# A change to a kernel

A Trainium2 kernel in raw Bass. Each change is traced through the code before it is run; then its result is given, and at the end why.

## The inputs

The reference program's inputs, by name, type and shape:

~~~text
L0_attn_a_x: float32 [4, 1024, 512]
L0_attn_a_Wqkv: float32 [512, 1536]
L0_attn_a_bqkv: float32 [1536]
L0_attn_a_Wo: float32 [512, 512]
L0_attn_a_bo: float32 [512]
L0_attn_b_W_in: float32 [5152, 512]
L0_attn_b_conv_w: float32 [4608, 1, 4]
L0_attn_b_conv_b: float32 [4608]
L0_attn_b_z_bias: float32 [512]
L0_attn_b_D: float32 [32]
L0_attn_b_W_out: float32 [512, 512]
L0_ffn_Wr: float32 [512, 8]
L0_ffn_br: float32 [8]
L0_ffn_Wd: float32 [8, 512, 16]
L0_ffn_bd: float32 [8, 16]
L0_ffn_Wu: float32 [8, 16, 512]
L0_ffn_bu: float32 [8, 512]
~~~

## The kernel

This version passes the check below. Parts that the changes do not touch are left out, as marked.

~~~python
from contextlib import ExitStack
import concourse.bass as bass
from concourse import mybir
F32 = mybir.dt.float32
F32R = mybir.dt.float32r
BF16 = mybir.dt.bfloat16
ALU = mybir.AluOpType
ACT = mybir.ActivationFunctionType
AX = mybir.AxisListType
P = 128
NB = 4
L = 1024
D = 512
TT = L // P
HALF = TT // 2
KT = D // P
HB = 512
HEADS, HS = 16, 32
GROUPS = HEADS * HS // P
# ... lines 20 to 32 stand in the diff
    return c, s, t0, (c + 1) * HB - t0
FIRST_OF = (0, 2, 1, 3)
ROW_BUFS = 4
# ... lines 36 to 39 left out
def first_at(ch):
    return FIRST_OF.index(ch) + 1
NEG = -1.0e30
STACK = 3 * HS
# ... lines 44 to 52 left out
TAPS = 4
# ... lines 54 to 64 left out
        self.sem, self.per = sem, per
    def wait(self, eng, n, k):
        eng.wait_ge(self.sem, n * self.per + (k + 1))
class Chain:
    def __init__(self, eng, sem, per, n):
        self.eng, self.sem, self.per, self.n, self.k = eng, sem, per, n, 0
# ... lines 71 to 73 left out
    def wait(self):
        self.eng.wait_ge(self.sem, self.n * self.per + self.k)
# ... lines 76 to 85 left out
def hybrid_layer(nc, x, Wqkv, bqkv, Wo, bo, W_in, conv_w, conv_b, z_bias, Dskip, W_out,
                 Wr, br, Wd, bd, Wu, bu, out):
    with ExitStack() as ctx:
        def sb(name, shape, dt=F32, at=ctx):
            return at.enter_context(nc.sbuf_tensor(name, shape, dt))
        def sem(name):
            return ctx.enter_context(nc.semaphore(name))
        def signal(name, per):
            return Signal(sem(name), per)
# ... lines 95 to 99 left out
        X = sb("X", [P, TT, D])
# ... lines 101 to 115 left out
        identb = sb("identb", [P, P], BF16)
        mask_ts = sb("mask_ts", [P, P], BF16)
        mask_st = sb("mask_st", [P, P], BF16)
        tri = sb("tri", [P, P])
        after = sb("after", [P, P], F32R)
        onesr = sb("onesr", [P, P], F32R)
        ones = sb("ones", [P, P])
        before = sb("before", [P, E, E])
        halfs = sb("halfs", [P, TT])
        headof = sb("headof", [P, 2])
        bqk = sb("bqk", [P, 2 * GROUPS])
# ... lines 127 to 140 left out
        xh = sb("xh", [P, 2, D])
        sl = [sb(f"sl{i}", [CROWS, P], F32R) for i in range(2)]
        ps = ctx.enter_context(nc.psum_tensor("ps", [P, 8, HB], F32))
# ... lines 144 to 152 left out
        s_pre_st = sem("s_pre_st")
# ... lines 154 to 159 left out
        s_tick = sem("s_tick")
# ... lines 161 to 166 left out
        wv_hi = signal("wv_hi", KT)
        wv_lo = signal("wv_lo", 1)
        s_wo = sem("s_wo")
        s_wout = sem("s_wout")
        wout_hi = signal("wout_hi", 1)
        wout_lo = signal("wout_lo", 1)
        ln_var = signal("ln_var", 2)
        ln_rstd = signal("ln_rstd", 2)
        ln_xh = signal("ln_xh", TT)
        ln_tp = signal("ln_tp", TT)
        ln_hi = signal("ln_hi", TT)
        ln_lo = signal("ln_lo", TT)
        v_pe = signal("v_pe", TT)
        v_done = signal("v_done", TT)
        w_pe = signal("w_pe", TT)
        w_add = signal("w_add", TT)
        s_qkw = sem("s_qkw")
        qkw_hi = signal("qkw_hi", 1)
        qkw_lo = signal("qkw_lo", 1)
# ... lines 186 to 192 stand in the diff
        a_max = signal("a_max", 16)
        m_pe = signal("m_pe", 1)
        m_act = signal("m_act", 1)
        st_pe = signal("st_pe", 12)
        ex = signal("ex", 12)
# ... lines 198 to 204 stand in the diff
        g_exp = signal("g_exp", 2)
        g_w = signal("g_w", 2)
        t_pe = signal("t_pe", TT)
        t_act = signal("t_act", TT)
        u_pe = signal("u_pe", TT)
        u_add = signal("u_add", TT)
        al_pe = signal("al_pe", TT)
        al_dve = signal("al_dve", TT)
        sp_act = signal("sp_act", 3)
        a_dve = signal("a_dve", 1)
        dc_pe = signal("dc_pe", 1)
        dc_act = signal("dc_act", 1)
        xzw_hi = signal("xzw_hi", 2 * KT)
        xzw_lo = signal("xzw_lo", 2 * KT)
        s_xz = [sem(f"s_xz{i}") for i in range(2)]
        xz_pe = signal("xz_pe", 8)
        xz_act = signal("xz_act", 8)
        xz_dve = signal("xz_dve", 4)
        xt_pe = signal("xt_pe", KT)
        xt_act = signal("xt_act", KT)
        bcw_hi = signal("bcw_hi", 1)
        bcw_lo = signal("bcw_lo", 1)
        s_bc = [sem(f"s_bc{i}") for i in range(2)]
        cp_pool = signal("cp_pool", 1)
        bc_pe = signal("bc_pe", 2)
        bc_act = signal("bc_act", 2)
        bc_dve = signal("bc_dve", 2)
        xd_pool = signal("xd_pool", 1)
# ... lines 233 to 242 left out
        xp_pool = signal("xp_pool", 1)
        sel_pool = signal("sel_pool", 4)
        st_pool = signal("st_pool", 1)
# ... lines 246 to 267 left out
        s_gate = sem("s_gate")
        s_kone = sem("s_kone")
        s_bias = sem("s_bias")
# ... lines 271 to 281 stand in the diff
        def start(eng, name):
            for s in SIGNALS_OF[name]:
                eng.sem_inc(s.sem, 1)
        with ExitStack() as c:
            tiles = sb("tiles", [P, 2, KT, KT * P], at=c)
# ... lines 287 to 292 left out
            stair = sb("stair", [STAIRS, P], at=c)
            sb("pre_room2", [P, 1392], at=c)
            grid = sb("grid", [CROWS, 2 * L], at=c)
# ... lines 296 to 320 stand in the diff
            ge_ = sb("ge_", [P, TT, E], at=c)
            gex = sb("gex", [P, TT, E], at=c)
            gsum = sb("gsum", [P, TT], at=c)
# ... lines 324 to 335 left out
        with ExitStack() as c:
# ... lines 337 to 361 left out
            LM = sb("LM", [P, 4, HB], at=c)
            sg = [sb(f"sg{i}", [CROWS, 2 * L], F32R, at=c) for i in range(2)]
# ... lines 364 to 370 left out
            Sc = dS[:, :, :].rearrange("p a t -> p (a t)").rearrange("p (q c) -> p q c", c=NC)
            SB_ = sb("SB", [P, NC, 2, HD], at=c)
            y1 = sb("y1", [P, 2, P], at=c)
# ... lines 374 to 389 stand in the diff
                sp.dma_start(dst, src, allow_slow_non_contiguous=True).then_inc(s, 16)
            sp.sem_inc(s_ysave, 64)
            def load_rows(n):
# ... lines 393 to 396 left out
            def group_weights(g):
                for w in range(2):
                    sp.dma_start(win_raw[:, 0, w, 1],
                                 Wqkv[:, bass.ds(g * P + w * D, P)].rearrange("(k p) n -> p k n", p=P)).then_inc(s_qkw, 16)
# ... lines 401 to 434 left out
            sp.dma_start(bu3[2 * E:3 * E, :].bitcast(F32), bul[2 * E:3 * E, :].bitcast(F32)).then_inc(s_pre_st, 16)
            sp.wait_ge(s_grid_pool, 6)
            sp.dma_start(grid_dram, grid[:, :]).then_inc(s_pre_st, 16)
            sp.wait_ge(s_pre_act, KT)
            sp.dma_start(wout_dram, wo[:, :, :].rearrange("p k n -> p (k n)")).then_inc(s_pre_st, 16)
# ... lines 440 to 443 left out
            sp.wait_ge(s_pre_st, 16 * 3)
            for t in range(TT):
                sp.sem_inc(s_out[t], 16)
            for end in (False, True):
# ... lines 448 to 475 stand in the diff
                    def pair_weights(j, par, w):
                        sp.dma_start(raw[:, par, w].rearrange("p k n -> p (k n)"),
                                     in_dram[bass.ds(j + (KT + w * PAIRS), 1)].rearrange("a p f -> p (a f)")).then_inc(s_bc[par], 16)
                    def store_decays():
                        cm_low.wait(sp, b, 1)
                        for c4 in range(4):
                            for h in range(2):
                                rows_ = slice(c4 * NH + h * PAIRS, c4 * NH + (h + 1) * PAIRS)
# ... lines 484 to 577 left out
        def _(pe):
# ... lines 579 to 624 left out
            def experts(n, f):
# ... lines 626 to 633 left out
                for t in range(TT + 1):
                    if t < TT:
                        if t % HALF == 0:
                            g_w.wait(pe, f, t // HALF + 1)
                        if t >= 2:
                            t_act.wait(pe, f, t - 1)
                        pe.transpose(ps[:, t % 2, 0:P], hg[:, t, :], ident[:, :])
                        pe.transpose(ps[0:3 * E, t % 2, P:2 * P], w3[:, t, :].bitcast(F32), ident[:, :]).then_inc(t_pe.sem, 1)
                    if t >= 1:
                        q = t - 1
                        t_act.wait(pe, f, q + 1)
                        if q >= 4:
# ... lines 646 to 652 stand in the diff
                for t in range(4):
                    for k in range(KT - 1):
                        part(t, k)
# ... lines 656 to 661 stand in the diff
                        i = part(t, k)
                    i.then_inc(w_pe.sem, 1)
                w_add.wait(pe, n, TT - 2)
            with pe.Fori(0, NB) as b:
                def value_part(t, k):
                    if k == 0:
                        if t == 0:
                            wv_lo.wait(pe, b, 1)
                        elif 2 <= t < 4:
                            v_done.wait(pe, b, t - 1)
                        elif t >= 4:
                            pj_lo.wait(pe, b * 4, first_at(t - 4))
                    tok = slice(t * P, (t + 1) * P)
# ... lines 675 to 678 left out
                def values(t):
                    ln_lo.wait(pe, b * 4, t + 1)
                    for k in range(KT):
                        value_part(t, k)
                def project(g, ch, first=False):
                    w, c = ch // 2, ch % 2
                    if ch == 0:
                        qkw_lo.wait(pe, b * 4 + g, 1)
                    elif not first:
                        pj_lo.wait(pe, b * 4 + g, ch)
                    cols = slice(c * HB, (c + 1) * HB)
                    for k in range(KT):
# ... lines 691 to 731 stand in the diff
                    if s == 0:
# ... lines 733 to 744 stand in the diff
                values(0)
                turn(b * 4, 2)
                values(1)
                for t in range(3, 6):
                    turn(b * 4, t)
                ln_lo.wait(pe, b * 4, 4)
                project(0, 0, True)
                turn(b * 4, 6)
                project(0, 2, True)
                turn(b * 4, 7)
                values(2)
                ln_lo.wait(pe, b * 4, TT)
                project(0, 1, True)
                project(0, 3, True)
                values(3)
                values(4)
                v_done.wait(pe, b, 4)
# ... lines 762 to 805 stand in the diff
                    return slice((c % 4) * 32, (c % 4 + 1) * 32), slice((c // 4) * P, (c // 4 + 1) * P)
                def decay_logits(t, tok):
# ... lines 808 to 821 left out
                def sums():
                    cm_dve.wait(pe, b, 1)
                    for k, src in enumerate((a_1, a_2)):
                        for c in range(NC):
                            rows_, cols = quarter(c)
# ... lines 827 to 957 left out
        def _(act):
# ... lines 959 to 982 left out
            def experts(n, f, meanwhile=None):
                def exponentials(h):
                    hs = slice(h * HALF, (h + 1) * HALF)
                    g_in.wait(act, f, h + 1)
                    act.activation(gex[:, hs, :], ge_[:, hs, :], ACT.Exp).then_inc(g_exp.sem, 1)
# ... lines 988 to 1000 left out
            def group_hi(n):
                act.wait_ge(s_qkw, n * 32 + 32)
                act.copy(win[:, 0, :, 0], win_raw[:, 0, :, 1]).then_inc(qkw_hi.sem, 1)
# ... lines 1004 to 1010 left out
            def value_hi(n):
                act.wait_ge(s_wv, n * 16 + 16)
                for k in range(KT):
                    act.copy(wv[:, 0, k, :], wv_raw[:, 1, k, :]).then_inc(wv_hi.sem, 1)
            value_hi(0)
            group_hi(0)
            with act.Fori(0, NB) as b:
                def project_hi(g, ch, first):
                    w, c = ch // 2, ch % 2
                    if ch == 0 and not first:
                        for i in range(2):
                            for hh in range(2):
                                act.wait_ge(s_stack[i][hh], (b * 4 + g) * 96)
# ... lines 1024 to 1036 stand in the diff
                project_hi(0, 2, True)
                turn(b * 4, (7,))
# ... lines 1039 to 1061 stand in the diff
                    act.wait_ge(s_xz[t % 2], (b * 4 + (t // 2 + 1)) * 16)
                    act.copy(win[:, t % 2, 0, 0], win_raw[:, t % 2, 0, 1]).then_inc(xzw_hi.sem, 1)
                for t in range(2):
# ... lines 1065 to 1067 left out
                act.activation(a_abs[:, :, :], a_raw[:, :, :], ACT.Abs).then_inc(sp_act.sem, 1)
                sp_act.wait(act, b, 1)
                act.activation(a_abs[:, :, :], a_abs[:, :, :], ACT.Exp, scale=-1.0).then_inc(sp_act.sem, 1)
                sp_act.wait(act, b, 2)
                act.activation(a_abs[:, :, :], a_abs[:, :, :], ACT.Ln, bias=1.0).then_inc(sp_act.sem, 1)
                def wide(bank):
                    return ps[:, bank:bank + 2, :].rearrange("p a c -> p (a c)")
# ... lines 1075 to 1078 left out
                for t in range(2 * KT):
# ... lines 1080 to 1084 left out
                    if t % 2:
                        act.activation(xT[:, m, :], wide(XZ_BANK[t]), ACT.Identity, scale=conv[:, m, TAPS - 1:TAPS],
                                       bias=conv[:, m, TAPS:TAPS + 1]).then_inc(xz_act.sem, 1)
# ... lines 1088 to 1103 left out
                def tap(n, par, w):
# ... lines 1105 to 1107 left out
                    act.activation((Bt, Ct)[w][:, par, :], wide(2 * w), ACT.Identity, scale=cpt[:, par, w, TAPS - 1:TAPS],
                                   bias=cpt[:, par, w, TAPS:TAPS + 1]).then_inc(bc_act.sem, 1)
# ... lines 1110 to 1150 left out
        def _(dve):
# ... lines 1152 to 1266 left out
            def wide(bank):
                return ps[:, bank:bank + 2, :].rearrange("p a c -> p (a c)")
# ... lines 1269 to 1290 left out
            with dve.Fori(0, NB) as b:
                def value(t):
# ... lines 1293 to 1295 left out
                    v_pe.wait(dve, b, t + 1)
                    dve.tensor_tensor(V[:, t, :], ps[:, value_bank(t), :], bvb[:, :], ALU.add).then_inc(v_done.sem, 1)
                def project_lo(g, ch, first):
                    w, c = ch // 2, ch % 2
# ... lines 1300 to 1306 stand in the diff
                        value(t)
                    elif t == 4:
                        project_lo(0, 0, True)
                    elif t == 5:
                        project_lo(0, 2, True)
                    elif t == 6:
                        value(2)
                by_tile(b * 4, behind, lambda: loaded(b, TT - 1), XN)
                project_lo(0, 1, True)
# ... lines 1316 to 1359 stand in the diff
                def decay_logit(t):
                    al_pe.wait(dve, b, t + 1)
                    dve.tensor_copy(a_raw[:, t, :], ps[:, 2 + t % 2, 0:NH]).then_inc(al_dve.sem, 1)
                dve.wait_ge(s_late, 16 * LATE)
                by_tile(b * 4 + 2, decay_logit, lambda: u_add.wait(dve, b * 2, TT), X)
                decay_logit(TT - 1)
                sp_act.wait(dve, b, 3)
                dve.tensor_scalar(a_raw[:, :, :], a_raw[:, :, :], 0.0, -1.0, ALU.max, ALU.mult).then_inc(s_ma, 1)
# ... lines 1368 to 1399 left out
                def conv_tap(n, par, w, k):
# ... lines 1401 to 1404 left out
                    dst, at = (Bt, Ct)[w], TAPS - 1 - k
# ... lines 1406 to 1474 left out
        def _(pool):
# ... lines 1476 to 1519 left out
            def until(sig, n, k):
                sig.wait(pool, n, k)
                pool.sem_inc(s_tick, 1)
# ... lines 1523 to 1529 left out
            def group_lo(n):
                until(qkw_hi, n, 1)
                lo_in_place(win[:, 0, :, 0], win[:, 0, :, 1], win_raw[:, 0, :, 1]).then_inc(qkw_lo.sem, 1)
            def value_lo(n):
                for k in range(KT):
                    until(wv_hi, n, k + 1)
                    i = lo_in_place(wv[:, 0, k, :], wv[:, 1, k, :], wv_raw[:, 1, k, :])
                i.then_inc(wv_lo.sem, 1)
            inverse_roots(0, (0,))
            value_lo(0)
            group_lo(0)
            with pool.Fori(0, NB) as b:
# ... lines 1542 to 1561 stand in the diff
                        pool.sem_inc(s_tick, 1)
                        i = pool.tensor_tensor(X[:, t, :], XN[:, t, :], bob[:, :], ALU.add)
# ... lines 1564 to 1589 stand in the diff
                for t in range(2 * KT):
                    until(xzw_hi, b, t + 1)
                    lo_in_place(win[:, t % 2, 0, 0], win[:, t % 2, 0, 1], win_raw[:, t % 2, 0, 1]).then_inc(xzw_lo.sem, 1)
                until(bcw_hi, b * PAIRS, 1)
                lo_in_place(win[:, 0, :, 0], win[:, 0, :, 1], raw[:, 0]).then_inc(bcw_lo.sem, 1)
                pool.memset(XP[:, :, :, :, :], 0.0)
                pool.memset(SB_[:, :, :, :], 0.0)
                until(dc_act, b, 1)
                pool.memset(etot[:, 0, :], 0.0).then_inc(s_zero, 1)
                pool.wait_ge(s_zero, b + 1)
                pool.sem_inc(s_tick, 1)
# ... lines 1601 to 1663 left out
~~~

## The check

Each version is built for the chip and then run in the instruction-level simulator with its race detector on. The run must end, and the outputs must be finite and agree with the reference within bounds. A version can fail by a data race, a semaphore race, a deadlock, NaN or inf, wrong values, a read of memory that it has not written, or a refusal by the build. The simulator fills memory that was never written with NaN and refuses most reads of bytes that still belong to an earlier tile.

## Change 1, to the kernel above

~~~diff
--- before.py
+++ after.py
@@ -20,13 +20,26 @@
 SCALE = float(HS) ** -0.5
 ORDER = [(0, 0), (0, 3), (0, 2), (0, 1), (1, 0), (1, 7), (1, 6), (1, 5), (1, 4), (1, 1), (1, 2), (1, 3)]
 UNITS = len(ORDER)
-SCORE_BANK = [2, 4, 2] + [4] * 7 + [2, 4]
-BANK_FREE = [-1, 0, 1, 2, 4, 5, 6, 7, 8, 9, 3, 10]
-AHEAD = {2: (0, 1, 2, 3), 3: (4, 5), 4: (6, 7), 5: (8, 9, 10, 11), 6: (12, 13), 7: (14, 15)}
-TURN_AT = 9
-PROJECT_AT = (4, 6, 8, 10)
-MAX_BANK = [0, 1, 2, 3, 0, 2, 0, 2]
-MAX_FREE = [-1, -1, 0, 0, 2, 4, 5, 6]
+SESSIONS = 5
+WEIGHED = [(0, 1), (2, 3), (4, 5), (6, 7), (8, 9, 10, 11)]
+MAX_GROUPS = [[(0, 7, 0)], [(0, 6, 0), (0, 0, 896)], [(0, 5, 0), (0, 1, 768)], [(0, 4, 0), (0, 2, 640)], [(0, 3, 0), (1, 3, 512)],
+              [(1, 4, 0), (1, 2, 640)], [(1, 5, 0), (1, 1, 768)], [(1, 6, 0), (1, 0, 896)], [(1, 7, 0)]]
+FILLING = [(0, 1), (2, 3), (4, 5), (6, 7), (8,)]
+FIRST_MAX_AT = [0, 512, 1024, 1536, 0, 1024, 0, 1024]
+FIRST_MAX_FREE = [-1, -1, 0, 0, 2, 4, 5, 6]
+HOMES = 5
+def home(pair, hh):
+    return (2 * pair + hh) % HOMES
+def mrow_parts(pair):
+    return 1 if home(pair, 0) + 1 == home(pair, 1) else 2
+def mrow_count(pair):
+    return sum(mrow_parts(q) for q in range(pair % 2, pair + 1, 2))
+MROWS = mrow_count(6)
+assert MROWS == mrow_count(7)
+QUARTERS = [[[(1, 0, 3), (1, 1, 0)], [(1, 1, 1)], [(1, 1, 2)], [(1, 1, 3)], []],
+            [[], [], [(0, 0, 0)], [(0, 0, 1)], [(0, 0, 2)]]]
+def score_bank(u):
+    return 2 + u % 2 * 2
 def span(u):
     c, s = ORDER[u]
     t0 = max(c * HB, s * P)
@@ -186,7 +199,6 @@
         pj = signal("pj", 4)
         pj_hi = signal("pj_hi", 4)
         pj_lo = signal("pj_lo", 4)
-        vg_done = signal("vg_done", 1)
         s_stack = [[sem(f"s_stack{i}_{hh}") for hh in range(2)] for i in range(2)]
         s_mrow = [sem(f"s_mrow{i}") for i in range(2)]
         a_pe = signal("a_pe", 16)
@@ -198,7 +210,7 @@
         pv = signal("pv", 12)
         o_copied = signal("o_copied", 2)
         o_rec = signal("o_rec", 2)
-        o_scaled = signal("o_scaled", 2)
+        o_scaled = [signal(f"o_scaled{c}", 1) for c in range(2)]
         z_pe = signal("z_pe", TT)
         z_dve = signal("z_dve", TT)
         g_in = signal("g_in", 2)
@@ -271,11 +283,11 @@
         s_zero = sem("s_zero")
         gate = signal("gate", KT)
         SIGNALS_OF = {
-            "vector": [wout_lo, bcw_lo, ln_var, ln_xh, ln_lo, v_done, w_add, pj_lo, a_max, o_copied, o_rec, z_dve, g_in, g_w, u_add,
+            "vector": [wout_lo, bcw_lo, ln_var, ln_xh, ln_lo, v_done, w_add, pj_lo, a_max, o_rec, z_dve, g_in, g_w, u_add,
                        al_dve, a_dve, cm_dve, cm_low, ed_in, xz_dve, bc_dve, scan, m_dve, y_mid, y_dve, gate],
-            "scalar": [wout_hi, wv_hi, qkw_hi, xzw_hi, bcw_hi, ln_hi, pj_hi, m_act, ex, g_exp, t_act, sp_act, dc_act, xz_act, xt_act, bc_act,
+            "scalar": [o_copied, wout_hi, wv_hi, qkw_hi, xzw_hi, bcw_hi, ln_hi, pj_hi, m_act, ex, g_exp, t_act, sp_act, dc_act, xz_act, xt_act, bc_act,
                        bt_act, cm_act, ed_act, ds_act, dt_act, seg_act],
-            "gpsimd": [wv_lo, qkw_lo, xzw_lo, ln_rstd, vg_done, o_scaled, cp_pool, xd_pool, xp_pool, sel_pool, st_pool],
+            "gpsimd": [wv_lo, qkw_lo, xzw_lo, ln_rstd, *o_scaled, cp_pool, xd_pool, xp_pool, sel_pool, st_pool],
             "tensor": [ln_tp, v_pe, w_pe, pj, a_pe, m_pe, st_pe, pv, z_pe, t_pe, u_pe, al_pe, dc_pe,
                        xz_pe, xt_pe, bc_pe, bt_pe, cm_pe, ds_pe, dt_pe, seg_pe, g_pe, yb_pe, ya_pe],
         }
@@ -296,25 +308,22 @@
             rows = [X[:, i * KT:(i + 1) * KT, :] for i in range(2)] + [more_rows[:, i] for i in range(2)]
         with ExitStack() as c:
             V = sb("V", [P, TT, D], at=c)
-            VG = sb("VG", [P, TT, P], at=c)
+            EV = [[None, None], [None, None]]
+            EV[0][0] = sb("EV00", [P, L], F32R, at=c)
             with ExitStack() as c2:
                 XN = sb("XN", [P, TT, D], at=c2)
             OT = sb("OT", [P, GROUPS, L], at=c)
-            def head_rows(i):
-                return [sb(f"{name}{i}", [STACK + 1, 2, L], F32R, at=c) for name in ("QS", "KS")]
             with ExitStack() as c2:
                 wv_raw = sb("wv_raw", [P, 2, KT, D], at=c2)
             with ExitStack() as c2:
                 wv = sb("wv", [P, 2, KT, D], F32R, at=c2)
-            second = head_rows(1)
-            rows_of = [head_rows(0), second]
-            QS, KS = ([rows_of[i][w] for i in range(2)] for w in range(2))
-            EV = [[sb(f"EV{w}{i}", [P, L], F32R, at=c) for i in range(2)] for w in range(2)]
-            PR = sb("PR", [P, 2, 2, HB], at=c)
+            PR = sb("PR", [P, 4, 2, HB], at=c)
+            EV[0][1] = sb("EV01", [P, L], F32R, at=c)
+            EV[1] = [sb(f"EV1{i}", [P, L], F32R, at=c) for i in range(2)]
+            QS = sb("QS", [STACK + 1, HOMES, L], F32R, at=c)
+            KS = sb("KS", [STACK + 1, HOMES, L], F32R, at=c)
             mneg = sb("mneg", [P, 2, TT], at=c)
             mrow = sb("mrow", [2 * TT, P], F32R, at=c)
-            OS = sb("OS", [P, HB], at=c)
-            rec = sb("rec", [P, HB], at=c)
         with ExitStack() as c:
             zf = sb("zf", [P, TT, ZC], at=c)
             gmx = sb("gmx", [P, TT], at=c)
@@ -374,16 +383,16 @@
             dec = sb("dec", [P, NC, NH], at=c)
             etot = sb("etot", [P, NC, NH], at=c)
         yt = xh[:, :, :].rearrange("p a d -> p (a d)")
+        den = xh
         block = ctx.enter_context(nc.Block())
         LOADS = 16
         LATE = 34
-        def stack(eng, hf, which=(0, 1)):
-            for hh in range(2):
-                j = 2 * hf + hh
-                for w in which:
-                    for r, part in enumerate(((0, 1, 0), (0, 0, 1))[w]):
-                        eng.dma_start((QS, KS)[w][hf][r * HS:(r + 1) * HS, hh, :].bitcast(F32),
-                                      EV[w][part][j * HS:(j + 1) * HS, :].bitcast(F32)).then_inc(s_stack[hf][hh], 16)
+        def stack(eng, pair, hh, which=(0, 1)):
+            j = (2 * pair + hh) % 4
+            for w in which:
+                for r, part in enumerate(((0, 1, 0), (0, 0, 1))[w]):
+                    eng.dma_start((QS, KS)[w][r * HS:(r + 1) * HS, home(pair, hh), :].bitcast(F32),
+                                  EV[w][part][j * HS:(j + 1) * HS, :].bitcast(F32)).then_inc(s_stack[pair % 2][hh], 16)
         @block.sync
         def _(sp):
             def load(dst, src, s=s_load):
@@ -448,28 +457,28 @@
                 with (sp.Fori(0, NB - 1) if not end else ExitStack()) as b_:
                     b = NB - 1 if end else b_
                     sp.dma_start(wo[:, :, :], Wo.rearrange("(k p) n -> p k n", p=P)).then_inc(s_wo, 16)
-                    def maxima(g, hf):
-                        m_act.wait(sp, b * 8 + g * 2 + hf, 1)
-                        sp.dma_start(QS[hf][STACK:STACK + 1, :, :].bitcast(F32), mrow[:, :].bitcast(F32)).then_inc(s_mrow[hf], 16)
                     pj_lo.wait(sp, b * 4, first_at(1))
-                    stack(sp, 0, (0,))
-                    maxima(0, 0)
-                    for last in (False, True):
-                        with (sp.Fori(0, GROUPS - 1) if not last else ExitStack()) as i:
-                            g = GROUPS - 1 if last else i
-                            if not last:
-                                pj.wait(sp, b * 4 + g, 4)
-                                sp.sem_inc(s_tick, 1)
-                                group_weights(g + 1)
-                            v_pe.wait(sp, b, TT)
-                            st_pe.wait(sp, b * 8 + g * 2, 0)
-                            stack(sp, 1)
-                            maxima(g, 1)
-                            if not last:
-                                pj_lo.wait(sp, b * 4 + g + 1, 4)
-                                st_pe.wait(sp, b * 8 + g * 2 + 1, 0)
-                                stack(sp, 0)
-                                maxima(g + 1, 0)
+                    for hh in range(2):
+                        stack(sp, 0, hh, (0,))
+                    pj.wait(sp, b * 4, 4)
+                    for hh in range(2):
+                        sp.wait_ge(s_stack[0][hh], b * (4 * 96) + 96)
+                    sp.sem_inc(s_tick, 1)
+                    group_weights(1)
+                    for hh in range(2):
+                        stack(sp, 1, hh)
+                    for g in range(GROUPS - 1):
+                        pj_lo.wait(sp, b * 4 + g + 1, 4)
+                        stack(sp, 2 * g + 2, 0)
+                        st_pe.wait(sp, b * 8 + g * 2 + 1, 0)
+                        stack(sp, 2 * g + 2, 1)
+                        if g < GROUPS - 2:
+                            pj.wait(sp, b * 4 + g + 1, 4)
+                            sp.sem_inc(s_tick, 1)
+                            group_weights(g + 2)
+                        stack(sp, 2 * g + 3, 0)
+                        st_pe.wait(sp, b * 8 + g * 2 + 2, 0)
+                        stack(sp, 2 * g + 3, 1)
                     def xz_weights(t):
                         r = (0 if t % 2 else Z_TILE) + t // 2
                         sp.dma_start(win_raw[:, t % 2, 0, 1].rearrange("p k n -> p (k n)"), in_dram[r]).then_inc(s_xz[t % 2], 16)
@@ -646,7 +655,7 @@
                             u_add.wait(pe, f, q - 3)
                         pe.matmul(ps[:, 4 + q % 4, :], hgT[:, q % 2, :], wu[:, :], start=True, stop=False)
                         pe.matmul(ps[:, 4 + q % 4, :], w3T[:, q % 2, :], bu3[:, :], start=False, stop=True).then_inc(u_pe.sem, 1)
-            def row_product(product, n, ready_before, ready):
+            def row_product(product, n, ready_before, ready, ready_later=lambda: None):
                 def part(t, k):
                     return product(ps[:, t % 4, :], k, t * P, k == 0, k == KT - 1)
                 ready_before()
@@ -656,6 +665,7 @@
                 ready()
                 for t in range(4):
                     part(t, KT - 1).then_inc(w_pe.sem, 1)
+                ready_later()
                 for t in range(4, TT):
                     w_add.wait(pe, n, t - 3)
                     for k in range(KT):
@@ -691,41 +701,59 @@
                         i = three(ps[:, 4 + ch if first else 7, :], win[:, 0, w, 0, k, :], win[:, 0, w, 1, k, :],
                                   uh[:, k, cols], ul[:, k, cols], k == 0, k == KT - 1)
                     i.then_inc(pj.sem, 1)
-                def scores_a(p, slot, occ, t16):
+                flat = ps[:, 0:4, :].rearrange("p a c -> p (a c)")
+                def scores_a(pair, tiles):
+                    begun = set()
+                    def first_of(at):
+                        new = at // HB not in begun
+                        begun.add(at // HB)
+                        return new
+                    for hh, t, off in tiles:
+                        at = off + t * P
+                        pe.matmul(flat[:, at:at + P], identb[:, :], mask_ts[:, :], start=first_of(at), stop=False, skip_group_check=True)
+                    for hh, t, off in tiles:
+                        n = (t + 1) * P
+                        for c in range(0, n, HB):
+                            m = min(HB, n - c)
+                            i = pe.matmul(flat[:, off + c:off + c + m], QS[0:STACK, home(pair, hh), t * P:(t + 1) * P],
+                                          KS[0:STACK, home(pair, hh), c:c + m], start=first_of(off + c), stop=True, skip_group_check=True)
+                        i.then_inc(a_pe.sem, 1)
+                def first_scores_a(p, t16):
                     hh, t = t16 // TT, t16 % TT
                     if t == 0:
-                        pe.wait_ge(s_stack[slot][hh], occ * 96 + 96)
-                    free = MAX_FREE[t] + hh * TT
+                        pe.wait_ge(s_stack[0][hh], b * 4 * 96 + 96)
+                    free = FIRST_MAX_FREE[t] + hh * TT
                     if free > 0:
                         a_max.wait(pe, p, free)
-                    b0 = MAX_BANK[t]
-                    n = (t + 1) * P
-                    for c in range(0, n, HB):
-                        m = min(HB, n - c)
-                        diag = c + m == n
-                        i = pe.matmul(ps[:, b0 + c // HB, 0:m], QS[slot][0:STACK, hh, t * P:(t + 1) * P],
-                                      KS[slot][0:STACK, hh, c:c + m], start=True, stop=not diag)
-                        if diag:
-                            i = pe.matmul(ps[:, b0 + c // HB, m - P:m], identb[:, :], mask_ts[:, :], start=False, stop=True)
-                    i.then_inc(a_pe.sem, 1)
+                    scores_a(0, [(hh, t, FIRST_MAX_AT[t])])
+                def group_scores_a(p, pair, j):
+                    tiles = MAX_GROUPS[j]
+                    if j in (0, 4):
+                        pe.wait_ge(s_stack[pair % 2][j // 4], (b * 4 + pair // 2) * 96 + 96)
+                    if j:
+                        a_max.wait(pe, p, sum(len(x) for x in MAX_GROUPS[:j]))
+                    scores_a(pair, tiles)
                 def turn_maxima(p):
                     a_max.wait(pe, p, 16)
                     pe.transpose(ps[0:2 * TT, 0, 0:P], mneg[:, :, :].rearrange("p h t -> p (h t)"), ident[:, :]).then_inc(m_pe.sem, 1)
-                def scores_b(p, slot, occ, u):
-                    c, s, t0, n = span(u)
-                    if u == 0:
-                        pe.wait_ge(s_mrow[slot], occ * 16 + 16)
-                        if slot == 1:
-                            pe.wait_ge(s_kone, b * 2 + 2)
-                    ex.wait(pe, p, BANK_FREE[u])
-                    diag = s * P >= c * HB
-                    for hh in range(2):
-                        i = pe.matmul(ps[:, SCORE_BANK[u] + hh, 0:n], KS[slot][:, hh, s * P:(s + 1) * P],
-                                      QS[slot][:, hh, t0:t0 + n], start=True, stop=not diag)
-                        if diag:
-                            i = pe.matmul(ps[:, SCORE_BANK[u] + hh, 0:P], identb[:, :], mask_st[:, :], start=False, stop=True)
-                    i.then_inc(st_pe.sem, 1)
-                def weigh(p, hf, u):
+                def scores_b(p, pair, units):
+                    for u in units:
+                        c, s, t0, n = span(u)
+                        if u == 0:
+                            pe.wait_ge(s_mrow[pair % 2], b * (MROWS * 16) + mrow_count(pair) * 16)
+                            if pair == 1:
+                                pe.wait_ge(s_kone, b * 2 + 2)
+                        ex.wait(pe, p, max(u - 1, 0))
+                        if s * P >= c * HB:
+                            for hh in range(2):
+                                pe.matmul(ps[:, score_bank(u) + hh, 0:P], identb[:, :], mask_st[:, :], start=True, stop=False, skip_group_check=True)
+                    for u in units:
+                        c, s, t0, n = span(u)
+                        for hh in range(2):
+                            i = pe.matmul(ps[:, score_bank(u) + hh, 0:n], KS[:, home(pair, hh), s * P:(s + 1) * P],
+                                          QS[:, home(pair, hh), t0:t0 + n], start=s * P < c * HB, stop=True, skip_group_check=True)
+                        i.then_inc(st_pe.sem, 1)
+                def weigh(p, g, hf, u):
                     c, s, t0, n = span(u)
                     at = t0 - c * HB
                     ex.wait(pe, p, u + 1)
@@ -733,12 +761,12 @@
                         o_copied.wait(pe, p, c)
                     last = u == UNITS - 1 or ORDER[u + 1][0] != c
                     for hh in range(2):
-                        h = (2 * hf + hh) * HS
+                        h = g * P + (2 * hf + hh) * HS
                         o, r = hf * 64 + hh * HS, (1 - hf) * 64 + hh * HS
-                        pe.matmul(ps[o:o + HS, 6, at:at + n], VG[:, s, h:h + HS],
-                                  PR[:, u % 2, hh, 0:n], start=(s == 0), stop=last)
+                        pe.matmul(ps[o:o + HS, 6, at:at + n], V[:, s, h:h + HS],
+                                  PR[:, u % 4, hh, 0:n], start=(s == 0), stop=last)
                         i = pe.matmul(ps[r:r + HS, 6, at:at + n], ones[:, 0:HS],
-                                      PR[:, u % 2, hh, 0:n], start=(s == 0), stop=last)
+                                      PR[:, u % 4, hh, 0:n], start=(s == 0), stop=last)
                     i.then_inc(pv.sem, 1)
                 turn(b * 4, 0)
                 turn(b * 4, 1)
@@ -762,44 +790,43 @@
                 for t16 in range(16):
                     if t16 in BETWEEN:
                         value_part(*BETWEEN[t16])
-                    scores_a(b * 8, 0, b * 4, t16)
+                    first_scores_a(b * 8, t16)
                 for k in range(2):
                     value_part(7, k)
                 turn_maxima(b * 8)
                 for k in range(2, KT):
                     value_part(7, k)
                 pe.wait_ge(s_kone, b * 2 + 1)
-                scores_b(b * 8, 0, b * 4, 0)
+                scores_b(b * 8, 0, (0,))
+                v_done.wait(pe, b, 6)
+                scores_b(b * 8, 0, (1,))
                 v_done.wait(pe, b, TT)
                 pe.sem_inc(s_tick, 1)
-                for last in (False, True):
-                    with (pe.Fori(0, GROUPS - 1) if not last else ExitStack()) as i_:
-                        g = GROUPS - 1 if last else i_
-                        for hf in range(2):
-                            p = b * 8 + g * 2 + hf
-                            occ = b * 4 + g
-                            ahead = not (last and hf)
-                            for u in range(UNITS):
-                                if u == TURN_AT and ahead:
-                                    turn_maxima(p + 1)
-                                if u < UNITS - 1:
-                                    scores_b(p, hf, occ, u + 1)
-                                elif ahead:
-                                    scores_b(p + 1, 1 - hf, occ + hf, 0)
-                                if u == 0:
-                                    vg_done.wait(pe, p, 1)
-                                weigh(p, hf, u)
-                                if ahead:
-                                    for t16 in AHEAD.get(u, ()):
-                                        if t16 == 2:
-                                            ex.wait(pe, p, 3)
-                                        scores_a(p + 1, 1 - hf, occ + hf, t16)
-                                if hf == 0 and not last and u in PROJECT_AT:
-                                    project(g + 1, PROJECT_AT.index(u))
+                for g in range(GROUPS):
+                    for hf in range(2):
+                        p = b * 8 + g * 2 + hf
+                        pair = g * 2 + hf
+                        ahead = (g, hf) != (GROUPS - 1, 1)
+                        for k in range(SESSIONS):
+                            if ahead:
+                                group_scores_a(p + 1, pair + 1, FILLING[k][0])
+                            scores_b(p, pair, (2 * k + 2, 2 * k + 3))
+                            if hf == 0 and g < GROUPS - 1 and k < 4:
+                                project(g + 1, k)
+                            if ahead:
+                                for j in FILLING[k][1:]:
+                                    group_scores_a(p + 1, pair + 1, j)
+                            if k == SESSIONS - 1 and ahead:
+                                turn_maxima(p + 1)
+                            for u in WEIGHED[k]:
+                                weigh(p, g, hf, u)
+                        if ahead:
+                            scores_b(p + 1, pair + 1, (0, 1))
                 pe.wait_ge(s_wo, b * 16 + 16)
                 row_product(lambda dst, k, t0, first, end:
                             pe.matmul(dst, OT[:, k, t0:t0 + P], wo[:, k, :], start=first, stop=end),
-                            b * 2, lambda: o_scaled.wait(pe, b * 8 + 5, 2), lambda: o_scaled.wait(pe, b * 8 + 7, 2))
+                            b * 2, lambda: o_scaled[0].wait(pe, b * 4 + 2, 1), lambda: o_scaled[0].wait(pe, b * 4 + 3, 1),
+                            lambda: o_scaled[1].wait(pe, b * 4 + 3, 1))
                 pe.wait_ge(s_pre_st, 16 * 3)
                 experts(b * 4 + 1, b * 2)
                 def quarter(c):
@@ -1024,13 +1051,19 @@
                     pj.wait(act, b * 4 + g, first_at(ch) if first else ch + 1)
                     act.sem_inc(s_tick, 1)
                     act.activation(EV[w][0][:, c * HB:(c + 1) * HB], ps[:, 4 + ch if first else 7, :], ACT.Identity,
-                                   bias=bqk[:, w * GROUPS:w * GROUPS + 1] if first else
-                                   bqk[:, bass.ds(g + w * GROUPS, 1)]).then_inc(pj_hi.sem, 1)
-                def maxima(p, prev_slot, prev_occ):
+                                   bias=bqk[:, g + w * GROUPS:g + w * GROUPS + 1]).then_inc(pj_hi.sem, 1)
+                def maxima(p, pair):
                     m_pe.wait(act, p, 1)
-                    if prev_slot is not None:
-                        act.wait_ge(s_mrow[prev_slot], prev_occ * 16 + 16)
+                    if pair > 0:
+                        act.wait_ge(s_mrow[1 - pair % 2], b * (MROWS * 16) + mrow_count(pair - 1) * 16)
                     act.copy(mrow[:, :], ps[0:2 * TT, 0, 0:P]).then_inc(m_act.sem, 1)
+                    m_act.wait(act, p, 1)
+                    first = home(pair, 0)
+                    if mrow_parts(pair) == 1:
+                        act.dma_start(QS[STACK:STACK + 1, first:first + 2, :].bitcast(F32), mrow[:, :].bitcast(F32)).then_inc(s_mrow[pair % 2], 16)
+                    else:
+                        for hh in range(2):
+                            act.dma_start(QS[STACK:STACK + 1, home(pair, hh), :].bitcast(F32), mrow[hh * TT:(hh + 1) * TT, :].bitcast(F32)).then_inc(s_mrow[pair % 2], 16)
                 turn(b * 4, range(6))
                 project_hi(0, 0, True)
                 turn(b * 4, (6,))
@@ -1039,23 +1072,43 @@
                 project_hi(0, 1, True)
                 project_hi(0, 3, True)
                 pj_lo.wait(act, b * 4, 4)
-                stack(act, 0, (1,))
-                maxima(b * 8, None, None)
-                for last in (False, True):
-                    with (act.Fori(0, GROUPS - 1) if not last else ExitStack()) as i_:
-                        g = GROUPS - 1 if last else i_
-                        for hf in range(2):
-                            p = b * 8 + g * 2 + hf
-                            for u in range(UNITS):
-                                n = span(u)[3]
-                                st_pe.wait(act, p, u + 1)
-                                act.activation(PR[:, u % 2, :, 0:n], ps[:, SCORE_BANK[u]:SCORE_BANK[u] + 2, 0:n], ACT.Exp, scale=SCALE).then_inc(ex.sem, 1)
-                                if u == TURN_AT and not (last and hf):
-                                    maxima(p + 1, hf, b * 4 + g)
-                                if hf == 0 and not last and u == 1:
-                                    group_hi(b * 4 + g + 1)
-                                if hf == 0 and not last and u - 1 in PROJECT_AT:
-                                    project_hi(g + 1, PROJECT_AT.index(u - 1), False)
+                act.wait_ge(s_pre_st, 16 * 3)
+                for hh in range(2):
+                    stack(act, 0, hh, (1,))
+                group_hi(b * 4 + 1)
+                maxima(b * 8, 0)
+                def exponentials(p, u):
+                    n = span(u)[3]
+                    st_pe.wait(act, p, u + 1)
+                    act.activation(PR[:, u % 4, :, 0:n], ps[:, score_bank(u):score_bank(u) + 2, 0:n], ACT.Exp, scale=SCALE).then_inc(ex.sem, 1)
+                def take(p, g, hf, c):
+                    pv.wait(act, p, 4 if c == 0 else 12)
+                    o_scaled[c].wait(act, b * 4 + g, 0)
+                    mine, other = slice(hf * 64, (hf + 1) * 64), slice((1 - hf) * 64, (2 - hf) * 64)
+                    act.copy(den[mine, c, :], ps[other, 6, :])
+                    act.copy(OT[mine, g, c * HB:(c + 1) * HB], ps[mine, 6, :]).then_inc(o_copied.sem, 1)
+                exponentials(b * 8, 0)
+                exponentials(b * 8, 1)
+                for g in range(GROUPS):
+                    for hf in range(2):
+                        p = b * 8 + g * 2 + hf
+                        ahead = (g, hf) != (GROUPS - 1, 1)
+                        for k in range(SESSIONS):
+                            for u in (2 * k + 2, 2 * k + 3):
+                                if u == UNITS - 1 and ahead:
+                                    maxima(p + 1, g * 2 + hf + 1)
+                                if u < UNITS:
+                                    exponentials(p, u)
+                            if hf == 0 and g < GROUPS - 1 and k < 4:
+                                project_hi(g + 1, k, False)
+                            if k == 1:
+                                take(p, g, hf, 0)
+                                if hf == 1 and g < GROUPS - 2:
+                                    group_hi(b * 4 + g + 2)
+                        take(p, g, hf, 1)
+                        if ahead:
+                            for u in range(2):
+                                exponentials(p + 1, u)
                 experts(b * 4 + 1, b * 2)
                 act.wait_ge(s_late, 16 * LATE)
                 def xz_hi(t):
@@ -1300,7 +1353,7 @@
                     cols = slice(c * HB, (c + 1) * HB)
                     pj_hi.wait(dve, b * 4 + g, first_at(ch) if first else ch + 1)
                     dve.scalar_tensor_tensor(EV[w][1][:, cols], ps[:, 4 + ch if first else 7, :],
-                                             bqk[:, w * GROUPS:w * GROUPS + 1] if first else bqk[:, bass.ds(g + w * GROUPS, 1)],
+                                             bqk[:, g + w * GROUPS:g + w * GROUPS + 1],
                                              EV[w][0][:, cols].bitcast(F32), ALU.add, ALU.subtract).then_inc(pj_lo.sem, 1)
                 def behind(t):
                     if t < 2:
@@ -1316,44 +1369,46 @@
                 project_lo(0, 3, True)
                 for t in range(3, 5):
                     value(t)
-                def maximum(p, t16):
-                    hh, t = t16 // TT, t16 % TT
-                    a_pe.wait(dve, p, t16 + 1)
-                    b0 = MAX_BANK[t]
-                    dve.tensor_reduce(mneg[:, hh, t:t + 1], wide(b0)[:, 0:(t + 1) * P], AX.X, ALU.max, negate=True).then_inc(a_max.sem, 1)
-                def take(p, c):
-                    pv.wait(dve, p, 4 if c == 0 else 12)
-                    o_scaled.wait(dve, p, c)
-                    dve.tensor_copy(OS[:, :], ps[:, 6, :]).then_inc(o_copied.sem, 1)
-                def invert(p, hf, c, q, parts):
+                flat = ps[:, 0:4, :].rearrange("p a c -> p (a c)")
+                def maximum(p, nth, hh, t, off):
+                    a_pe.wait(dve, p, nth + 1)
+                    dve.tensor_reduce(mneg[:, hh, t:t + 1], flat[:, off:off + (t + 1) * P], AX.X, ALU.max, negate=True).then_inc(a_max.sem, 1)
+                def group_maxima(p, j):
+                    nth = sum(len(x) for x in MAX_GROUPS[:j])
+                    for tile in MAX_GROUPS[j]:
+                        maximum(p, nth + len(MAX_GROUPS[j]) - 1, *tile)
+                def invert(g, c, q):
                     if q == 0:
-                        o_copied.wait(dve, p, c + 1)
-                    cols = slice(q * HB // parts, (q + 1) * HB // parts)
-                    i = dve.reciprocal(rec[hf * 64:(hf + 1) * 64, cols], OS[(1 - hf) * 64:(2 - hf) * 64, cols])
-                    if q == parts - 1:
+                        o_copied.wait(dve, b * 8 + g * 2 + 1, c + 1)
+                    part = den[:, c, q * P:(q + 1) * P]
+                    i = dve.reciprocal(part, part)
+                    if q == 3:
                         i.then_inc(o_rec.sem, 1)
                 for t16 in range(16):
-                    maximum(b * 8, t16)
+                    maximum(b * 8, t16, t16 // TT, t16 % TT, FIRST_MAX_AT[t16 % TT])
                     if BETWEEN.get(t16, (0, 0))[1] == KT - 1:
                         value(BETWEEN[t16][0])
                 value(7)
-                for last in (False, True):
-                    with (dve.Fori(0, GROUPS - 1) if not last else ExitStack()) as i_:
-                        g = GROUPS - 1 if last else i_
-                        for hf in range(2):
-                            p = b * 8 + g * 2 + hf
-                            for u in range(UNITS):
-                                if u == 3:
-                                    take(p, 0)
-                                if not (last and hf):
-                                    for t16 in AHEAD.get(u, ()):
-                                        maximum(p + 1, t16)
-                                if hf == 0 and not last and u in PROJECT_AT:
-                                    project_lo(g + 1, PROJECT_AT.index(u), False)
-                                if u in (8, 9):
-                                    invert(p, hf, 0, u - 8, 2)
-                            take(p, 1)
-                            invert(p, hf, 1, 0, 1)
+                for g in range(GROUPS):
+                    for hf in range(2):
+                        p = b * 8 + g * 2 + hf
+                        ahead = (g, hf) != (GROUPS - 1, 1)
+                        for k in range(SESSIONS):
+                            quarters = [(g - back, c, q) for back, c, q in QUARTERS[hf][k] if g >= back]
+                            for i, j in enumerate(FILLING[k]):
+                                if ahead:
+                                    group_maxima(p + 1, j)
+                                if i == 0 and hf == 0:
+                                    for quarter in quarters:
+                                        invert(*quarter)
+                                    if g < GROUPS - 1 and k < 4:
+                                        project_lo(g + 1, k, False)
+                            if hf == 1:
+                                for quarter in quarters:
+                                    invert(*quarter)
+                invert(GROUPS - 1, 0, 3)
+                for q in range(4):
+                    invert(GROUPS - 1, 1, q)
                 dve.wait_ge(s_bias, b + 1)
                 add_tiles(b * 2, w_pe, w_add, 0, b * 4 + 1, X)
                 experts(b * 4 + 1, b * 2, b * 4 + 2, lambda: w_add.wait(dve, b * 2, TT))
@@ -1542,20 +1597,12 @@
                 inverse_roots(b * 4, (1,))
                 until(ln_rstd, b * 4, 2)
                 until(qkw_lo, b * 4, 1)
-                pool.memset(KS[0][STACK:STACK + 1, :, :].bitcast(F32), 1.0).then_inc(s_kone, 1)
-                pool.wait_ge(s_kone, b * 2 + 1)
-                def values(g, hf):
-                    at = g * P + hf * 64
-                    pool.tensor_copy(VG[:, :, hf * 64:(hf + 1) * 64],
-                                     V[:, :, at:at + 64] if isinstance(g, int) else V[:, :, bass.ds(at, 64)]
-                                     ).then_inc(vg_done.sem, 1)
-                until(v_done, b, TT)
-                for hf in range(2):
-                    values(0, hf)
-                until(vg_done, b * 8 + 1, 1)
-                pool.memset(KS[1][STACK:STACK + 1, :, :].bitcast(F32), 1.0).then_inc(s_kone, 1)
-                pool.wait_ge(s_kone, b * 2 + 2)
+                pool.wait_ge(s_pre_st, 16 * 3)
                 pool.sem_inc(s_tick, 1)
+                for i, homes in enumerate((slice(0, 2), slice(2, HOMES))):
+                    pool.memset(KS[STACK:STACK + 1, homes, :].bitcast(F32), 1.0).then_inc(s_kone, 1)
+                    pool.wait_ge(s_kone, b * 2 + i + 1)
+                    pool.sem_inc(s_tick, 1)
                 def residual():
                     for t in range(TT):
                         pool.wait_ge(s_out[t], b * 16 + 16)
@@ -1564,26 +1611,18 @@
                     i.then_inc(s_bias, 1)
                     pool.wait_ge(s_bias, b + 1)
                     pool.sem_inc(s_tick, 1)
-                for which in range(3):
-                    first, last = which == 0, which == 2
-                    with (pool.Fori(1, GROUPS - 1) if which == 1 else ExitStack()) as i_:
-                        g = 0 if first else GROUPS - 1 if last else i_
-                        for hf in range(2):
-                            p = b * 8 + g * 2 + hf
-                            if hf == 0 and not last:
-                                group_lo(b * 4 + g + 1)
-                                until(qkw_lo, b * 4 + g + 1, 1)
-                                if first:
-                                    residual()
-                            for c in range(2):
-                                until(o_rec, p, c + 1)
-                                dst = OT[hf * 64:(hf + 1) * 64, g, c * HB:(c + 1) * HB] if isinstance(g, int) else \
-                                    OT[hf * 64:(hf + 1) * 64, bass.ds(g, 1), c * HB:(c + 1) * HB].rearrange("p a t -> p (a t)")
-                                pool.tensor_tensor(dst, OS[hf * 64:(hf + 1) * 64, :], rec[hf * 64:(hf + 1) * 64, :], ALU.mult).then_inc(o_scaled.sem, 1)
-                                until(o_scaled, p, c + 1)
-                            if not last:
-                                values(g + 1, hf)
-                                until(vg_done, p + 2, 1)
+                group_lo(b * 4 + 1)
+                until(qkw_lo, b * 4 + 1, 1)
+                residual()
+                for g in range(GROUPS):
+                    if g < GROUPS - 2:
+                        group_lo(b * 4 + g + 2)
+                        until(qkw_lo, b * 4 + g + 2, 1)
+                    for c in range(2):
+                        until(o_rec, b * 4 + g, c + 1)
+                        part = OT[:, g, c * HB:(c + 1) * HB]
+                        pool.tensor_tensor(part, part, den[:, c, :], ALU.mult).then_inc(o_scaled[c].sem, 1)
+                        until(o_scaled[c], b * 4 + g, 1)
                 inverse_roots(b * 4 + 1)
                 inverse_roots(b * 4 + 2)
                 pool.wait_ge(s_late, 16 * LATE)
~~~

### Trace

1. The hunks, in order.
 - Constants: session tables, `MAX_GROUPS`, five `HOMES`, `mrow_parts`, `QUARTERS`, `score_bank` (banks 2–3 and 4–5).
 - Signals: `vg_done` removed, `o_scaled` split per column half, `o_copied` moved to ACT.
 - SBUF: `VG`, `OS`, `rec` removed; `EV00` placed after `V`; `PR` four deep; `QS`/`KS` with five homes; `den = xh`.
 - SP: unrolled stacks, `group_weights`; `maxima` DMA moved to ACT.
 - PE: `ready_later`; grouped scores in banks 0–1; masks first; `weigh` reads `V`.
 - ACT: `take` copies bank 6 into `den` and `OT`.
 - DVE: `invert` works in place on `den`.
 - Pool: `KS` ones, `residual` moved, scaling in place in `OT`.

2. Constants. Homes of pairs 0 to 7 are (0,1), (2,3), (4,0), (1,2), (3,4), (0,1), (2,3), (4,0). `mrow_parts` is 1,1,2,1,1,1,1,2. Even pairs sum to 5 and odd pairs to 5, so the assert holds and `b * (MROWS * 16)` is right for both semaphores. `MAX_GROUPS` holds 1+2+2+2+2+2+2+2+1 = 16 tiles, matching `a_max` per 16.

3. Are homes overwritten while being read? `stack(sp, 2, 0)` writes home 4, which pairs 0 and 1 do not use. `stack(sp, 2, 1)` writes home 0 after `st_pe.wait(sp, b * 8 + 1, 0)`, when all twelve units of pair 0 are done. Pair 3 writes home 1 (pair 0) and then home 2 after pair 1 is done. At g=2, pair 6 writes home 2 (pair 3) and home 3 after pair 4; pair 7 writes home 4 (pair 4) and home 0 after pair 5. All are covered by the printed waits.

4. Stack counts. One call posts 2×3 DMAs of 16, which is 96, on `s_stack[pair % 2][hh]`. Waits ask `(b * 4 + pair // 2) * 96 + 96`. Could a later pair's increment meet an earlier wait? Pair 2 starts after `pj_lo` of group 1, and `project_hi(1, 0, False)` first waits for pairs 0 and 1 in full. It cannot.

5. Could this hang? Group 1 weights need the pair 0 stacks; ACT issues its half before `group_hi(b * 4 + 1)`. Pair 2's hh=1 tiles begin at `j == 4`, in p=1, after pair 0 has ended. `take` at g=1 waits for `o_scaled[0]` of g=0; its last quarter `(1, 0, 3)` runs in session 0 of g=1 and `take` comes in session 1. No cycle shows.

6. PSUM. `scores_a` on tile (0,7,0): the mask at column 896 starts bank 1, the product at 0 starts bank 0, and the product at 512 runs with start=False. Under the Trainium skill's PSUM page, a start clears the bank's bits, so columns 512–895 overwrite and 896–1023 add to the mask. That is right. `scores_b` diagonals work likewise. Later maxima groups end at column 1024, so they stay in banks 0–1, away from banks 2–5.

7. `PR` slots. Unit u reuses the slot of u−4. At session k, unit 2k+2 is scored after `weigh(2k-2)` in PE order, and its `st_pe` gates the exponential. Units 0 and 1 of the next pair follow the weighing of 8 and 9. Bank reuse: `ex.wait(pe, p, max(u - 1, 0))` covers unit u−2. Closed. `PR` lies over `wv`, whose last use, `value_part(7, k)`, precedes the first `st_pe` on PE.

8. `take` and `den`. For hf=0, `mine` is partitions 0–63 and the denominators lie in partitions 64–127 of bank 6; `den[mine]` receives them and `OT[mine]` the sums. Both copies precede the `o_copied` increment, which PE and DVE wait for. The operands are legal for ScalarE.

9. The new write to `OT`: who held those bytes before? The printed allocation is
 `with ExitStack() as c2: XN = sb("XN", [P, TT, D], at=c2)`
 `OT = sb("OT", [P, GROUPS, L], at=c)`.
 `XN` is 8×512×4 = 16384 bytes per partition and is released at once; `OT` is 4×1024×4 = 16384 bytes. With a scoped allocator `OT` takes exactly the bytes of `XN`. `OT[:, 0, 0:512]` is `XN[:, 0, :]`, and `OT[:, 0, 512:1024]` is `XN[:, 1, :]`.

10. Who still reads `XN`? Pool, in `residual`: `pool.tensor_tensor(X[:, t, :], XN[:, t, :], bob[:, :], ALU.add)` for t=0 to 7, after `until(qkw_lo, b * 4 + 1, 1)`. Before the change Pool itself wrote `OT`, after `residual()` and its `pool.wait_ge(s_bias, b + 1)`, so queue and wait ordered it. Now ACT writes `OT`.

11. Does ACT wait for `residual`? `take(b * 8, 0, 0, 0)` waits for `pv` count 4 and `o_scaled[0].wait(act, b * 4, 0)`. For b=0 that asks for 0×1+1 = 1, which `start` gives. For later b it is met by the previous batch's last scaling. Neither mentions `s_bias`.

12. Is there an indirect path? Before this `take`, ACT waits on `st_pe`, `pj`, `m_pe`, `s_stack`, `s_mrow` and `s_qkw`. PE waits on `s_kone`, `qkw_lo` of group 1, `a_max`, `pj_lo`, `ex` and `v_done`. Pool posts `s_kone` and `qkw_lo` of group 1 before `residual` begins. DVE's printed waits here are on PE and ACT; its `dve.wait_ge(s_bias, b + 1)` comes after all groups. The next Pool signal, `qkw_lo` of group 2, is first needed in `project(2, 0)` at p=2. So the takes of p=0 and p=1 have no path from Pool's reads of `XN`. The bytes of `XN[:, 0, :]` and `XN[:, 1, :]` are read by Pool and written by ACT unordered.

13. Could timing hide it? Pool may have finished tile 0 by then, but that is speed, not order. The Trainium skill's overview says the engines run independently and synchronise only through semaphores. The race detector looks for exactly such a pair.

14. Remaining places. Group-by-group scaling: `o_rec` at quarter 3 and `o_scaled[c]` of per 1 match `b * 4 + g`. `row_product` reads OT columns 0–511 after `o_scaled[0]` of the last group, and 512–1023 after `o_scaled[1]`. `V` is read directly by PE after `v_done` reaches TT. Space in this scope grows by 8 KiB; the total cannot be formed from the printed lines.

15. Ranking. The ordering, deadlock and value checks of steps 2–8 close. The one open fault is ACT's first `take` into `OT` over `XN`, unordered with Pool's `residual`. The absence of an order holds on every schedule, and is met in the first batch. The forecast is a data race.

Verdict before the run: it fails with a data race (chance of passing: 12 in 100).

### Result

The version failed with a data race.

~~~text
RaceCondition: Single-core race (core 0)
WRITE(OT) without proper synchronization with prior op READ(XN) which is Pool instruction #51, but this WRITE is only synchronized with Pool instructions through #50.
Prior Instruction I-9514 :  PL TensorTensor out=[dt.float32@X_set:[[4096, 128], [1, 512]]] in=[dt.float32@XN_set:[[4096, 128], [1, 512]], dt.float32@bob_set:[[512, 128], [1, 512]]] op=AluOpType.add 
Current Instruction I-6067 : ACT TensorCopy out=[dt.float32@OT_set:[[4096, 64], [1, 512]]] in=[dt.float32@ps_set+3072:[[4096, 64], [1, 512]]]  update:S[o_copied]++1
~~~

## Trying a fix

Steps 9 to 12 found this fault: the write of `OT` is `act.copy(OT[mine, g, c * HB:(c + 1) * HB], ps[mine, 6, :])` on 64 partitions, and Pool instruction #51 is `residual`'s read of `XN`, one beyond the #50 that ACT is synchronized through. ACT needs `s_bias` before its first `take`.

~~~diff
--- before.py
+++ after.py
@@ -1085,4 +1085,6 @@
                     pv.wait(act, p, 4 if c == 0 else 12)
                     o_scaled[c].wait(act, b * 4 + g, 0)
+                    if (g, hf, c) == (0, 0, 0):
+                        act.wait_ge(s_bias, b + 1)
                     mine, other = slice(hf * 64, (hf + 1) * 64), slice((1 - hf) * 64, (2 - hf) * 64)
                     act.copy(den[mine, c, :], ps[other, 6, :])
~~~

`s_bias` reaches `b + 1` only with the last of the eight reads of `XN`, and every later `take` follows on ACT. Pool reaches `residual` after group 1's `qkw_lo`, whose ACT half is issued before the takes, so no cycle shows. Pool waits for its own increment, so the next batch's increment is ordered after it. The risk left is a second fault in the moved buffers, whose earlier owners are partly in left-out lines. Chance of passing: 77 in 100.

The patched version passed the check.

The run confirms that the first takes now follow Pool's reads of `XN`; the patched version was not run on a chip. The patch cures the fault, but gives up overlap: the first `take`, its `den` copy included, waits for all eight tiles, though group 0 overlays only tiles 0 and 1. A wait directly before the `OT` copy would spare the `den` copy (not run). The run also clears the moved buffers' owners, a doubt that rested on left-out lines, in the simulator only.

## Why change 1 failed

The rule that decides the case, from the race message, is that a write must be ordered after an earlier read of the same bytes, even when the two tensors have different names. Before the change Pool both read `XN` and wrote `OT`, with `pool.wait_ge(s_bias, b + 1)` between. By the Trainium skill's overview, engines synchronise only through semaphores, so a chip could be harmed too: a late Pool read would add attention sums instead of `XN` (not run).

The trace in hindsight. The forecast was right, and by the real cause; steps 9 to 12 decided it. Step 12 is false in "Before this `take`, ACT waits on ... `s_mrow`": within the batch, `maxima` waits for that only if `pair > 0`, first at unit 11 in session 4, after the session 1 `take`. The list also omits `pj_lo` and `s_pre_st`; the conclusion stands. Step 14 is false in "reads OT columns 0–511 after `o_scaled[0]` of the last group": for k 0 to 2 the wait is group 2's (`b * 4 + 2`), and only k=3 waits for the last group. The overlap that step 9 inferred from the allocator is borne out by the message, and step 13's doubt about timing is settled by it. The space total that step 14 left open was no obstacle: the patched version built and passed.

To carry over. When a write into a buffer laid over a released one moves to another engine, list the remaining readers of the bytes it writes, and find for each a chain of waits, direct or through other engines, that puts the new write after that read.
